# A change to a kernel

A Trainium2 kernel in raw Bass. Each change is traced through the code before it is run; then its result is given, and at the end why.

## The inputs

From the reference program:

~~~python
kernel_name = 'mk_xattn_ffn_d2_seqx_r4_28ab5e'
~~~

The reference program's inputs, by name, type and shape:

~~~text
x: float32 [4, 512, 256]
ctx_1024: float32 [4, 512, 256]
L0_xattn_Wq: float32 [256, 256]
L0_xattn_bq: float32 [256]
L0_xattn_Wk: float32 [256, 256]
L0_xattn_bk: float32 [256]
L0_xattn_Wv: float32 [256, 256]
L0_xattn_bv: float32 [256]
L0_xattn_Er: float32 [512, 16]
L0_ffn_ln1_w: float32 [256]
L0_ffn_ln1_b: float32 [256]
L0_ffn_ln2_w: float32 [256]
L0_ffn_ln2_b: float32 [256]
L0_ffn_Wqkv: float32 [256, 768]
L0_ffn_bqkv: float32 [768]
L0_ffn_Wo: float32 [256, 256]
L0_ffn_bo: float32 [256]
L0_ffn_gate_W: float32 [256, 8]
L0_ffn_fc1_w: float32 [8, 1024, 256]
L0_ffn_fc1_b: float32 [8, 1024]
L0_ffn_fc2_w: float32 [8, 256, 1024]
L0_ffn_fc2_b: float32 [8, 256]
L1_xattn_Wq: float32 [256, 16, 64]
L1_xattn_bq: float32 [16, 64]
L1_xattn_Wk: float32 [256, 16, 64]
L1_xattn_bk: float32 [16, 64]
L1_xattn_Wv: float32 [256, 16, 64]
L1_xattn_bv: float32 [16, 64]
L1_xattn_Wo: float32 [16, 64, 256]
L1_xattn_bo: float32 [256]
L1_ffn_router_w: float32 [16, 256]
L1_ffn_router_b: float32 [16]
L1_ffn_expert_w: float32 [16, 256, 256]
~~~

## The kernel

This version passes the check below. Parts that the changes do not touch are left out, as marked.

~~~python
from contextlib import ExitStack
import concourse.bass as bass
from concourse import mybir
ALU = mybir.AluOpType
ACT = mybir.ActivationFunctionType
AX = mybir.AxisListType
F32 = mybir.dt.float32
F32R = mybir.dt.float32r
BF16 = mybir.dt.bfloat16
I32 = mybir.dt.int32
P = 128
D = 256
DK = D // P
B, S = 4, 512
T = B * S
TB = T // P
RT = S // P
H0, DH0 = 16, 16
HG = P // DH0
HH = H0 // HG
IT = P // HG
# ... lines 22 to 25 left out
H1, DH1 = 16, 64
HP = H1 // 2
IT1 = P // 2
VW1 = DH1 + 1
# ... lines 30 to 51 left out
COLS = {}
# ... lines 53 to 55 left out
    COLS[_name] = _at
    _at += _n
NCOLS = _at
def build(nc, A, out):
    with ExitStack() as ctx:
        sem = lambda name: ctx.enter_context(nc.semaphore(name))
        base = nc.sbuf_base + 31 & ~31
        at = [base]
# ... lines 64 to 79 left out
        NT = place("NT", [P, DK, T], F32)
# ... lines 81 to 87 left out
        KT = place("KT", [P, HH, T], F32, rKT)
# ... lines 89 to 93 left out
        QB = place("QB", [P, HH, S, HG], F32, rQB)
# ... lines 95 to 129 left out
        W1 = place("W1", [P, 3, DK, H1 * DH1], F32, rR1)
        WO1 = place("WO1", [P, 8, D], F32, rR1 + 24 * KB)
        CTb = place("CTb", [P, DK, S], F32, rKT)
        K1hi = place("K1hi", [P, HP, S], F32R, rQB)
        K1lo = place("K1lo", [P, HP, S], F32R, rWF)
        O1 = place("O1", [P, RT, H1 * DH1], F32, rQB + 16 * KB)
        V1 = place("V1", [P, RT, H1, VW1], F32, rVE)
        QBhi = [place(f"QBhi{i}", [P, S, 2], F32R, rPT + 4 * KB * i) for i in range(2)]
        QBlo = [place(f"QBlo{i}", [P, S, 2], F32R, rKT + 8 * KB + 4 * KB * i) for i in range(2)]
        q1hi = place("q1hi", [P, S], F32R, rPT + 24 * KB)
        q1lo = place("q1lo", [P, S], F32R, rPT + 26 * KB)
        PT1 = [place(f"PTb{i}", [P, RT, 2 * P], F32, rPT + 8 * KB + 4 * KB * i) for i in range(2)]
        O1T = [place(f"O1T{i}", [P, 8, P], F32, rPT + 16 * KB + 4 * KB * i) for i in range(2)]
        rows1 = place("rows1", [P, H1 * DH1 + D], F32, rW0)
# ... lines 144 to 157 left out
        cols = place("cols", [P, NCOLS], F32)
# ... lines 159 to 172 left out
        gB = place("gB", [P, TB], F32)
        gC = place("gC", [P, TB], F32)
        gT = place("gT", [E0, TB, P], F32, rQS)
        PS = [ctx.enter_context(nc.psum_tensor(f"PS{i}", [P, 512], F32)) for i in range(8)]
        SC, TR, OB, G = PS[0:3], PS[3:5], PS[5], PS[6:8]
# ... lines 178 to 184 stand in the diff
        g_full = [sem(f"g_full{i}") for i in range(2)]
# ... lines 186 to 203 stand in the diff
            return G[i]
        def wrote(ins, name, j):
            ins.then_inc(g_full[slot(name, j)[0]], 1)
        def bank_for_read(eng, name, j, b=0, per=0):
            i, k = slot(name, j, b, per)
            eng.wait_ge(g_full[i], k + 1)
            return G[i]
        def has_read(ins, name, j):
            ins.then_inc(g_free[slot(name, j)[0]], 1)
        def wait_stored(eng, name, j, b=0, per=0):
            i, k = slot(name, j, b, per)
            eng.wait_ge(g_free[i], k + 1)
        def wait_all_stored(eng, name):
# ... lines 217 to 222 stand in the diff
            def __init__(self, tag):
                self.sc = sem(tag + "_scores")
                self.nm = sem(tag + "_negmax")
                self.ex = sem(tag + "_exp")
                self.tr = sem(tag + "_transposed")
# ... lines 228 to 255 left out
        s_khi = sem("a1_keys_high")
# ... lines 257 to 266 left out
        def _(sp):
            sp.dma_start(CT0[:], A["ctxT"].rearrange("(k p) t -> p k t", p=P)).then_inc(ld["ctx0"], 16)
            for i, w in enumerate(("wq0T", "wk0T", "wv0T")):
                sp.dma_start(W0[:, i], A[w].rearrange("(k p) n -> p k n", p=P)).then_inc(ld["w0"], 16)
            for dst, src in ((cols[:], A["cols"]), (idf[:], A["ident"]), (hm4[:], A["hm4"]), (hm8[:], A["hm8"]),
                             (sel_f[:], A["sel"]), (mask_f[:], A["maskc"])):
                sp.dma_start(dst, src).then_inc(ld["const"], 16)
            for i, r in enumerate(("bv0", "bvf", "bof")):
                sp.dma_start(rows0[:, i], A[r].partition_broadcast(P)).then_inc(ld["const"], 16)
            sp.dma_start(X[:], A["x"].rearrange("(t p) d -> p t d", p=P)).then_inc(ld["x"], 16)
            sp.wait_ge(s_er0, 1)
            for g in range(HG):
                sp.dma_start(ErS[DH0 * g:DH0 * g + DH0, g:g + S], A["ErT"]).then_inc(ld["er"], 16)
# ... lines 280 to 283 left out
            sp.dma_start(WF[:], A["wqkv"].rearrange("(k p) n -> p k n", p=P)).then_inc(ld["wf"], 16)
            sp.dma_start(WO[:], A["wo"].rearrange("(k p) n -> p k n", p=P)).then_inc(ld["wf"], 16)
            sp.dma_start(GW[:], A["gate_w"].rearrange("(k p) n -> p k n", p=P)).then_inc(ld["late"], 16)
            sp.dma_start(RW[:], A["rwT"].rearrange("(k p) n -> p k n", p=P)).then_inc(ld["late"], 16)
            sp.dma_start(fc2b[:], A["fc2b"]).then_inc(ld["late"], 16)
            sp.dma_start(rb_row[:], A["rb"].partition_broadcast(P)).then_inc(ld["late"], 16)
            sp.dma_start(B1[:], A["fc1b"]).then_inc(ld["late"], 16)
            def expert_weights(e):
                sp.dma_start(EW[:, e, 0:DK * F0].rearrange("p (k f) -> p k f", k=DK),
                             A["fc1T"][e].rearrange("(k p) f -> p k f", p=P)).then_inc(ld["ew"], 16)
                sp.dma_start(EW[:, e, DK * F0:].rearrange("p (k d) -> p k d", k=FK),
                             A["fc2T"][e].rearrange("(k p) d -> p k d", p=P)).then_inc(ld["ew"], 16)
            sp.wait_ge(atf.sc, B * NUA)
            for e in (0, 1, 2):
                expert_weights(e)
            sp.wait_ge(atf.pv, B * NG)
            for e in (6, 7):
                expert_weights(e)
            wait_all_stored(sp, "ont")
            expert_weights(4)
            wait_all_stored(sp, "wo")
            sp.dma_start(rconst[:], A["rconst"]).then_inc(ld["route"], 16)
            sp.dma_start(rtab[:], A["rtab"]).then_inc(ld["route"], 16)
# ... lines 307 to 309 left out
            wait_stored(sp, "rt0", 0)
            expert_weights(5)
            def load_tokens(j, s):
                sp.dma_start(xin[s][:], xs[bass.ds(j * P, P), :]).then_inc(s_xin[s], 16)
            def store_outputs(j, s):
                sp.wait_ge(s_e["ys"], j + 1)
                sp.dma_start(ys[bass.ds(j * P, P), :], ysb[s][:]).then_inc(s_yst[s], 16)
# ... lines 317 to 327 left out
            with sp.Fori(1, NT0 // 2 - 1) as jp:
                for s in range(2):
                    moe0_tile(2 * jp + s, s)
            moe0_tile(NT0 - 2, 0, last=True)
            moe0_tile(NT0 - 1, 1, last=True)
            store_outputs(NT0 - 1, 1)
            def context(b):
# ... lines 335 to 352 stand in the diff
                    sp.dma_start(WE[:, k, e0:e1], A["we"][e0:e1, k * P:k * P + P, :].rearrange("e p n -> p e n"))\
                        .then_inc(ld[name], 16)
            sp.wait_ge(s_m1, TB * E1 + 2 * TB)
            for i in range(4):
                sp.dma_start(out.rearrange("(t p) d -> p t d", p=P)[:, 4 * i:4 * i + 4], X[:, 4 * i:4 * i + 4])\
# ... lines 358 to 360 left out
        def _(pool):
# ... lines 362 to 364 left out
            pool.wait_ge(ld["const"], 16 * 9)
            for tb in range(TB):
                pool.wait_ge(ln_sem[1]["nrm"], tb + 1)
                nc.gpsimd.tensor_tensor(Hs[:, tb], Hs[:, tb], rows0[:, 2], ALU.add).then_inc(s_hb, 1)
            for tb in range(TB):
                wait_stored(pool, "wo", tb)
                nc.gpsimd.tensor_tensor(X[:, tb], X[:, tb], Hs[:, tb], ALU.add).then_inc(s_xh, 1)
            pool.wait_ge(s_xz, 16 * (NT0 // 8))
            pool.wait_ge(s_e["idx"], 2)
            for tb in range(TB):
                for i in range(TOP0):
                    pool.indirect_dma_start(xs, bass.IndirectOffsetOnAxis(pos[i][:, tb:tb + 1], 0), NM[:, tb, :],
# ... lines 377 to 379 left out
            for tb in range(TB):
                for i in range(TOP0):
                    pool.indirect_dma_start(YP[i][:, tb, :], None, ys,
                                            bass.IndirectOffsetOnAxis(pos[i][:, tb:tb + 1], 0))\
                        .then_inc(s_yp[tb // 4], 16)
            pool.wait_ge(ld["rows1"], 32)
            for tb in range(TB):
                pool.wait_ge(ln_sem[3]["nrm"], tb + 1)
                nc.gpsimd.tensor_tensor(X[:, tb], X[:, tb], rows1[:, H1 * DH1:], ALU.add).then_inc(s_xb, 1)
            for tb in range(TB):
                wait_stored(pool, "ln4", tb)
                t = slice(tb * P, tb * P + P)
                nc.gpsimd.tensor_tensor(NTlo[:, :, t], NT[:, :, t], NThi[:].bitcast(F32)[:, :, t], ALU.subtract)\
                    .then_inc(s_lo, 1)
        @block.tensor
        def _(pe):
            mm = nc.tensor.matmul
            def project(bank, w, src, n, m=P):
                for k in range(DK):
                    last = mm(bank[0:m, 0:n], w(k), src(k), start=(k == 0), stop=(k == DK - 1))
                return last
            def keys_values(name, wk, wv, src_k, src_v):
                for hh in range(HH):
                    for b in range(B):
                        j = hh * B + b
                        bank = bank_for_write(pe, name, j)
                        wrote(project(bank, lambda k: wk(k, hh), lambda k: src_k(k, b), S), name, j)
                for tb in range(TB):
                    j = 8 + tb
                    bank = bank_for_write(pe, name, j)
                    wrote(project(bank, lambda k: src_v(k, tb), wv, D), name, j)
            def ln_transposes(t, name, src):
                for tb in range(TB):
                    bank = bank_for_write(pe, name, tb)
# ... lines 414 to 417 left out
            def queries0(name, hh, b, w):
                per, j = HH * (1 + HG if name == "q0" else 1), hh * (1 + HG if name == "q0" else 1)
                bank = bank_for_write(pe, name, j, b, per)
                wrote(project(bank, lambda k: w(k, hh), lambda k: NT[:, k, bass.ds(b * S, S)], S), name, j)
            def repeat0(hh, b, h):
                per, j = HH * (1 + HG), hh * (1 + HG) + 1 + h
                if h == 0:
                    pe.wait_ge(s_qhi, b * HH + hh + 1)
                    wait_stored(pe, "q0", j - 1, b, per)
# ... lines 427 to 438 left out
            def attention0(a, b, rel, last):
                def scores(n):
# ... lines 441 to 449 left out
                    for i in range(tiles):
# ... lines 451 to 454 left out
                        ins = mm(SC[n % 3][:, o:o + w], QB[:, hh, t * IT:t * IT + IT, :].rearrange("p i h -> p (i h)"),
                                 KT[:, hh, bass.ds(b * S, w)], start=False, stop=not rel, skip_group_check=True)
                        for u in range(2 if rel else 0):
                            e = S - 1 - IT * t - 8 * u
                            ins = mm(SC[n % 3][64 * u:64 * u + 64, o:o + w],
                                     RB[:, hh, 2 * t + u].rearrange("p i h -> p (i h)"),
                                     ErS[:, e:e + w], start=False, stop=(u == 1), skip_group_check=True)
                    ins.then_inc(a.sc, 1)
                def transposes(n):
# ... lines 464 to 467 left out
                    for c in range(r + 1):
                        for i in range(tiles):
                            o = i * P * (r + 1) + c * P
                            ins = nc.tensor.transpose(TR[n % 2][:, (c * tiles + i) * P:(c * tiles + i + 1) * P],
                                                      Pb[:, n % 4, o:o + P], idf[:])
                    ins.then_inc(a.tr, 1)
                def values(g, h):
# ... lines 475 to 479 left out
                    for c in range(r + 1):
                        lhsT = PT[r % 2][:, c].rearrange("p s (i h) -> p (s i) h", h=HG)[:, :, h]
                        rhs = VE[:, bass.ds(b * RT + c, 1), hh * HG + h, :]
                        ins = mm(OB[:, h * VW0:h * VW0 + VW0], lhsT, rhs,
                                 start=(c == 0), stop=(c == r), skip_group_check=True)
                    if h == HG - 1:
                        ins.then_inc(a.pv, 1)
# ... lines 487 to 496 left out
            pe.wait_ge(ld["ctx0"], 16)
            pe.wait_ge(ld["w0"], 48)
            keys_values("kv0", lambda k, hh: W0[:, 1, k, hh * P:hh * P + P], lambda k: W0[:, 2, k, :],
                        lambda k, b: CT0[:, k, b * S:b * S + S], lambda k, tb: CT0[:, k, tb * P:tb * P + P])
            pe.wait_ge(ld["const"], 16 * 9)
            ln_transposes(0, "ln0", lambda tb: nrm[:, tb % 4])
            pe.wait_ge(ld["er"], 16 * HG)
# ... lines 504 to 511 left out
            pe.wait_ge(ld["wf"], 32)
# ... lines 513 to 519 left out
            for tb in range(TB):
                bank = bank_for_write(pe, "ont", tb)
                pe.wait_ge(atf.mu, NG * (tb // RT) + NG - tb % RT)
# ... lines 523 to 525 left out
            for tb in range(TB):
                bank = bank_for_write(pe, "wo", tb)
                wait_stored(pe, "ont", tb)
                wrote(project(bank, lambda k: NT[:, k, tb * P:tb * P + P], lambda k: WO[:, k, :], D), "wo", tb)
            ln_transposes(2, "ln2", lambda tb: NM[:, tb])
            pe.wait_ge(ld["late"], 80)
            wait_all_stored(pe, "ln2")
# ... lines 533 to 538 left out
            pe.wait_ge(ld["route"], 32)
# ... lines 540 to 547 left out
            wrote(last, "rank", 0)
            pe.wait_ge(s_gate, 1)
            for i in range(4):
                bank = bank_for_write(pe, "gt", i)
                for q in range(4):
                    last = nc.tensor.transpose(bank[0:E0, q * P:q * P + P], gat[:, i * 4 + q, 0:E0], idf[:])
                wrote(last, "gt", i)
            wait_all_stored(pe, "gt")
# ... lines 556 to 564 left out
            def expert_of(j):
                return pe.value_load(te[0:1, bass.ds(j, 1)])
            def down(j, e):
                pe.wait_ge(s_e["hT"], j + 1)
                for f in range(FK):
                    o = DK * F0 + f * D
                    last = mm(PS[5][:, 0:D], hT[:, f, :], EW[:, bass.ds(e, 1), o:o + D].rearrange("p e d -> p (e d)"),
                              start=(f == 0), stop=(f == FK - 1))
                last.then_inc(s_e["yp"], 1)
            def moe0_tile(j, s, xin_count, first=False, last=False):
# ... lines 575 to 577 left out
                for hf in range(2):
                    for k in range(DK):
                        o = k * F0 + hf * 512
                        ins = mm(PS[1 + hf][:], xT[:, k, :],
                                 EW[:, bass.ds(e, 1), o:o + 512].rearrange("p e f -> p (e f)"),
                                 start=(k == 0), stop=(k == DK - 1))
                    ins.then_inc(s_e["f"], 1)
                if not last:
                    tokens(1 - s, xin_count)
                if not first:
                    if not isinstance(j, int) or j >= 2:
                        pe.wait_ge(s_e["ys"], j - 1)
                    down(j - 1, e_last)
                for hf in range(2):
                    pe.wait_ge(s_e["hS"], 2 * j + 1 + hf)
                    for q in range(4):
                        f = hf * 4 + q
                        ins = nc.tensor.transpose(PS[3 + hf][:, q * P:q * P + P], hS[:, f * P:f * P + P], idf[:])
                    ins.then_inc(s_e["tr"], 1)
            pe.wait_ge(s_e["x"], TB)
            pe.wait_ge(s_e["te"], 1)
            pe.wait_ge(ld["ew"], 32 * E0)
            tokens(0, 16)
            moe0_tile(0, 0, 16, first=True)
            moe0_tile(1, 1, 32)
            with pe.Fori(1, NT0 // 2 - 1) as jp:
                for s in range(2):
                    moe0_tile(2 * jp + s, s, 16 * jp + 16 + 16 * s)
            moe0_tile(NT0 - 2, 0, 16 * (NT0 // 2))
            moe0_tile(NT0 - 1, 1, 0, last=True)
# ... lines 608 to 636 stand in the diff
                        ins = mm(SC[n % 3][:], q[p % 2][:, it * IT1:it * IT1 + IT1, :].rearrange("p i h -> p (i h)"),
                                 keys[:, p, :], start=(k == 0), stop=(k == 2))
                    ins.then_inc(at1.sc, 1)
                def transposes(n):
                    pe.wait_ge(at1.ex, b * 64 + n + 1)
                    if n >= 2:
                        pe.wait_ge(at1.pt, b * 64 + n - 1)
                    for c in range(RT):
# ... lines 645 to 647 left out
                def values(g):
                    p, r = divmod(g, 4)
                    pe.wait_ge(at1.pt, b * 64 + 2 * g + 2)
                    if g:
                        pe.wait_ge(at1.mu, b * 32 + g)
                    for h in range(2):
                        for c in range(RT):
                            lhsT = PT1[g % 2][:, c].rearrange("p (i h) -> p i h", h=2)[:, :, h]
# ... lines 656 to 663 stand in the diff
                        if n % 8 == 1 and n < 56:
                            queries(n // 8 + 1)
                        scores(n)
                    if 2 <= n < 66:
# ... lines 668 to 689 stand in the diff
            for tb in range(TB):
                for k in range(DK):
                    last = mm(bank[:, tb * E1:tb * E1 + E1], NT[:, k, tb * P:tb * P + P], RW[:, k, :],
                              start=(k == 0), stop=(k == DK - 1), skip_group_check=True)
            wrote(last, "rt1", 0)
            with pe.Fori(0, E1 // 4) as eq:
# ... lines 696 to 709 left out
        def _(act):
            af = nc.scalar.activation
            def ln_part(t, name, w=None, bcol=None, transposed=True, split=False):
                act.wait_ge(ln_sem[t]["var"], 1)
                af(sd[:], mv[:, :, 1], ACT.Sqrt, bias=eps_c[:, 0:1]).then_inc(ln_sem[t]["sd"], 1)
                for tb in range(TB if transposed else 0):
                    bank = bank_for_read(act, name, tb)
                    if split:
                        af(NThi[:, :, tb * P:tb * P + P], bank[:, 0:D].rearrange("p (k q) -> p k q", k=DK), ACT.Copy)
                    for k in range(DK):
                        if w is None:
                            last = af(NT[:, k, tb * P:tb * P + P], bank[:, k * P:k * P + P], ACT.Identity)
                        else:
                            last = af(NT[:, k, tb * P:tb * P + P], bank[:, k * P:k * P + P], ACT.Identity,
                                      scale=cols[:, w + k:w + k + 1], bias=cols[:, bcol + k:bcol + k + 1])
                    has_read(last, name, tb)
            def keys(name, bcol):
                for hh in range(HH):
                    for b in range(B):
                        bank = bank_for_read(act, name, hh * B + b)
                        ins = af(KT[:, hh, b * S:b * S + S], bank[:], ACT.Identity,
                                 bias=cols[:, bcol + hh:bcol + hh + 1])
                        has_read(ins, name, hh * B + b)
            def high_parts(hh, b):
                per, j = HH * (1 + HG), hh * (1 + HG)
                bank = bank_for_read(act, "q0", j, b, per)
                wait_stored(act, "q0", j - 1, b, per)
                af(qhi[:], bank[:], ACT.Identity, bias=cols[:, COLS["bq0"] + hh:COLS["bq0"] + hh + 1])\
                    .then_inc(s_qhi, 1)
            def attention0(a, b, rel, last):
                for n in range(NUA + 2):
                    if n < NUA:
# ... lines 742 to 750 left out
                        for i in range(tiles):
                            c = n % 4 * 4 + i
                            ins = af(Pb[:, n % 4, i * w:i * w + w], SC[n % 3][:, i * w:i * w + w], ACT.Exp,
                                     bias=nm[:, c:c + 1])
                        ins.then_inc(a.ex, 1)
# ... lines 756 to 765 left out
            act.wait_ge(ld["const"], 16 * 9)
            keys("kv0", COLS["bk0"])
            act.wait_ge(s_eps, 1)
            ln_part(0, "ln0")
            high_parts(0, 0)
            with act.Fori(0, B - 1) as b:
                attention0(at0, b, True, False)
            attention0(at0, B - 1, True, True)
            ln_part("h", None, transposed=False)
            ln_part(1, "ln1", COLS["ln1w"], COLS["ln1b"])
            keys("kvf", COLS["bqkv"] + 2)
            with act.Fori(0, B - 1) as b:
                attention0(atf, b, False, False)
            attention0(atf, B - 1, False, True)
            for tb in range(TB):
                bank = bank_for_read(act, "ont", tb)
                has_read(af(NT[:, :, tb * P:tb * P + P], bank[:, 0:D].rearrange("p (k q) -> p k q", k=DK),
                            ACT.Copy), "ont", tb)
            ln_part(2, "ln2", COLS["ln2w"], COLS["ln2b"])
            act.wait_ge(s_rt["in0"], 1)
            af(lg2[:, :, 0:E0], lg2[:, :, 0:E0], ACT.Exp).then_inc(s_rt["exp0"], 1)
            for i in range(4):
                bank = bank_for_read(act, "gt", i)
                has_read(af(gT[:, i * 4:i * 4 + 4, :], bank[0:E0, :].rearrange("p (q c) -> p q c", q=4), ACT.Copy),
                         "gt", i)
            def tokens(j):
                act.wait_ge(s_e["xt"], j + 1)
                for k in range(DK):
                    w, bcol = COLS["ln2w"] + k, COLS["ln2b"] + k
                    last = af(xT[:, k, :], PS[0][:, k * P:k * P + P], ACT.Identity, scale=cols[:, w:w + 1],
                              bias=cols[:, bcol:bcol + 1])
                last.then_inc(s_e["xT"], 1)
            def moe0_tile(j, s, last=False):
# ... lines 799 to 801 left out
                for f in range(FK):
                    if f % 4 == 0:
                        act.wait_ge(s_e["tr"], 2 * j + 1 + f // 4)
                    ins = af(hT[:, f, :], PS[3 + f // 4][:, f % 4 * P:f % 4 * P + P], ACT.Gelu,
                             bias=b1c[s][:, f:f + 1])
                ins.then_inc(s_e["hT"], 1)
            tokens(0)
            moe0_tile(0, 0)
            moe0_tile(1, 1)
            with act.Fori(1, NT0 // 2 - 1) as jp:
                for s in range(2):
# ... lines 813 to 824 stand in the diff
                        if n >= 4:
                            act.wait_ge(at1.tr, b * 64 + n - 3)
                        af(Pb[:, n % 4, :], SC[n % 3][:], ACT.Exp, bias=nm[:, n % 4 * 4:n % 4 * 4 + 1])\
                            .then_inc(at1.ex, 1)
                    if n >= 2:
                        m = n - 2
                        g = m // 2
                        act.wait_ge(at1.tr, b * 64 + m + 1)
                        if m % 2 == 0 and g >= 2:
# ... lines 834 to 845 stand in the diff
        @block.vector
        def _(dve):
            v = nc.vector
            done = [0]
            def link(ins):
                done[0] += 1
                ins.then_inc(chain, 1)
                dve.wait_ge(chain, done[0])
            def ln_part(t, name, src, dst, ready=None):
                for tb in range(TB):
                    if ready:
                        ready(tb)
                    last = v.bn_stats(st[:, tb, :], src(tb))
                link(last)
                for tb in range(TB):
                    last = v.bn_aggr(mv[:, tb, :], st[:, tb, :])
                last.then_inc(ln_sem[t]["var"], 1)
                dve.wait_ge(ln_sem[t]["sd"], 1)
                link(v.reciprocal(rstd[:], sd[:]))
                for tb in range(TB):
                    if name and tb >= 4:
                        i, k = slot(name, tb - 4)
                        dve.wait_ge(g_full[i], k + 1)
                    v.tensor_scalar(dst(tb), src(tb), mv[:, tb, 0:1], rstd[:, tb:tb + 1], ALU.subtract, ALU.mult)\
                        .then_inc(ln_sem[t]["nrm"], 1)
            def values(name, row):
                for tb in range(TB):
                    bank = bank_for_read(dve, name, 8 + tb)
                    has_read(v.tensor_tensor(VE[:, tb, :, 0:DH0], bank[:, 0:D].rearrange("p (h d) -> p h d", d=DH0),
                                             rows0[:, row].rearrange("p (h d) -> p h d", d=DH0), ALU.add),
                             name, 8 + tb)
            def spread(out, bank, bcol, mask):
                n, m = out.shape[1], out.shape[2]
                return v.scalar_tensor_tensor(out, bank.unsqueeze(2).to_broadcast([P, n, m]),
                                              cols[:, bcol:bcol + 1], mask[:].unsqueeze(1).to_broadcast([P, n, m]),
                                              ALU.add, ALU.mult)
            def spread0(name, bcol, hh, b, part, parts):
                per, j = HH * (1 + HG if name == "q0" else 1), hh * (1 + HG if name == "q0" else 1)
                bank = bank_for_read(dve, name, j, b, per)
                if name == "q0":
                    dve.wait_ge(s_qhi, b * HH + hh + 1)
                n = S // parts
                ins = spread(QB[:, hh, part * n:part * n + n], bank[:, part * n:part * n + n], bcol + hh, hm4)
                if name == "qf" and part == parts - 1:
                    has_read(ins, name, j)
            def low_parts(hh, b):
                per, j = HH * (1 + HG), hh * (1 + HG)
                bank = bank_for_read(dve, "q0", j, b, per)
                bq = COLS["bq0"] + hh
                has_read(v.scalar_tensor_tensor(qlo[:], bank[:], cols[:, bq:bq + 1], qhi[:].bitcast(F32),
                                                ALU.add, ALU.subtract), "q0", j)
            def spread_repeated(hh, b, h):
                per, j = HH * (1 + HG), hh * (1 + HG) + 1 + h
                bank = bank_for_read(dve, "q0", j, b, per)
                has_read(v.tensor_tensor(RB[:, hh, :, :, h], bank[:].rearrange("p (a g) -> p a g", g=8),
                                         hm4[:].unsqueeze(1).to_broadcast([P, S // 8, 8]), ALU.mult), "q0", j)
# ... lines 902 to 913 left out
            def negmax(a, b, n, per, tiles, w):
                dve.wait_ge(a.sc, b * per + n + 1)
                if n >= 4:
                    dve.wait_ge(a.ex, b * per + n - 3)
# ... lines 918 to 920 left out
            def normalised(a, dst, heads, width, g, b, per):
                dve.wait_ge(a.pv, b * per + g + 1)
                if g:
                    dve.wait_ge(a.mu, b * per + g)
                o = OB[:, 0:heads * width].rearrange("p (h w) -> p h w", w=width)
                v.reciprocal(rec[:, 0:heads], o[:, :, width - 1]).then_inc(a.rc, 1)
                dve.wait_ge(a.rc, b * per + g + 1)
# ... lines 928 to 930 left out
            def attention0(a, b, to_x, last):
                def output(g):
                    hh, r = GROUPS[g]
                    off = (b * RT + r) * D + hh * P
                    if to_x:
# ... lines 936 to 940 left out
                        v.tensor_tensor(x, x, tmp[:], ALU.add).then_inc(a.o, 1)
# ... lines 942 to 955 left out
            dve.wait_ge(ld["const"], 16 * 9)
# ... lines 957 to 970 left out
            dve.wait_ge(at0.o, NG * B)
# ... lines 972 to 982 left out
                has_read(v.tensor_tensor(Hs[:, tb], bank[:, 0:D], Hs[:, tb], ALU.add), "wo", tb)
            ln_part(2, None, lambda tb: Hs[:, tb], lambda tb: NM[:, tb],
                    ready=lambda tb: wait_stored(dve, "wo", tb))
# ... lines 986 to 997 left out
            ins = v.tensor_copy(lg[:, :, 0:E0], bank[:, 0:TB * E0].rearrange("p (t e) -> p t e", e=E0))
            has_read(ins, "rt0", 0)
            wait_stored(dve, "rt0", 0)
# ... lines 1001 to 1008 left out
            v.tensor_tensor(lg2[:, :, 0:E0], lg[:, :, 0:E0], over(gA[:], E0), ALU.subtract).then_inc(s_rt["in0"], 1)
# ... lines 1010 to 1017 left out
            dve.wait_ge(ld["route"], 32)
            bank = bank_for_read(dve, "rank", 0)
            has_read(v.tensor_copy(rk[:], bank[:, 0:(TB + 1) * E0].rearrange("p (t e) -> p t e", e=E0)), "rank", 0)
            wait_stored(dve, "rank", 0)
            link(v.tensor_tensor(lg2[:, 0:E0, 0:TB], rk[:, TB, :].unsqueeze(2).to_broadcast([P, E0, TB]),
                                 k128.unsqueeze(1).to_broadcast([P, E0, TB]), ALU.is_gt))
            link(v.tensor_reduce(tiles[:], lg2[:, 0:E0, 0:TB], AX.X, ALU.add))
            link(v.tensor_tensor(lg2[:, 0:E0, 0:E0], tiles[:].unsqueeze(1).to_broadcast([P, E0, E0]), upto, ALU.mult))
            link(v.tensor_reduce(ends[:], lg2[:, 0:E0, 0:E0], AX.X, ALU.add))
            link(v.tensor_tensor(diff[:], ends[:], tiles[:], ALU.subtract))
            link(v.tensor_scalar(starts[:], diff[:], float(P), 1.0, ALU.mult, ALU.add))
            link(v.tensor_tensor(rk[:, 0:TB, :], rk[:, 0:TB, :], starts[:].unsqueeze(1).to_broadcast([P, TB, E0]),
                                 ALU.add))
            link(v.tensor_tensor(rk[:, 0:TB, :], rk[:, 0:TB, :], msk[:, 0:TB, :], ALU.mult))
            link(v.tensor_reduce(pos_f[0][:], rk[:, 0:TB, :], AX.X, ALU.max))
            link(v.tensor_reduce(gA[:], rk[:, 0:TB, :], AX.X, ALU.add))
            link(v.tensor_tensor(pos_f[1][:], gA[:], pos_f[0][:], ALU.subtract))
            for i in range(TOP0):
                v.tensor_scalar(pos[i][:], pos_f[i][:], 1.0, None, ALU.subtract).then_inc(s_e["idx"], 1)
            for i in range(TOP0):
                link(v.tensor_tensor(lg2[:, :, 0:E0], rk[:, 0:TB, :], over(pos_f[i][:], E0), ALU.is_equal))
                link(v.tensor_tensor(lg2[:, :, 0:E0], lg2[:, :, 0:E0], gat[:, :, 0:E0], ALU.mult))
                link(v.tensor_reduce(gpair[i][:], lg2[:, :, 0:E0], AX.X, ALU.add))
            each = jtab.unsqueeze(2).to_broadcast([P, NT0, E0])
            link(v.tensor_tensor(pick[:], ends[:].unsqueeze(1).to_broadcast([P, NT0, E0]), each, ALU.is_le))
            link(v.tensor_reduce(te_f[:], pick[:], AX.X, ALU.add))
# ... lines 1044 to 1047 left out
            dve.wait_ge(ld["late"], 80)
            for f in range(FK):
                link(v.tensor_tensor(prod[:], pick[:], B1[:, f, :].unsqueeze(1).to_broadcast([P, NT0, E0]), ALU.mult))
                link(v.tensor_reduce(B1t[:, :, f], prod[:], AX.X, ALU.add))
            for tb in range(TB):
                dve.wait_ge(s_e["y"], tb + 1)
                dve.wait_ge(s_xh, tb + 1)
                v.tensor_tensor(X[:, tb], PS[2 + tb % 4][:, 0:D], X[:, tb], ALU.add).then_inc(s_e["x"], 1)
# ... lines 1056 to 1060 left out
            def moe0_tile(j, s, stored, first=False):
                if not isinstance(j, int) or j >= 2:
                    dve.wait_ge(s_e["hT"], j - 1)
                v.tensor_scalar(b1c[s][:], B1t[:].rearrange("p j f -> p (j f)")[:, bass.ds(j * FK, FK)], 0.0, None,
                                ALU.add).then_inc(s_e["b1"], 1)
                for hf in range(2):
                    dve.wait_ge(s_e["f"], 2 * j + 1 + hf)
                    if not first and hf == 0:
                        dve.wait_ge(s_e["tr"], 2 * j)
                    v.tensor_copy(hS[:, hf * 512:hf * 512 + 512], PS[1 + hf][:]).then_inc(s_e["hS"], 1)
                if not first:
                    outputs(j - 1, 1 - s, stored)
            dve.wait_ge(s_e["x"], TB)
            moe0_tile(0, 0, None, first=True)
            moe0_tile(1, 1, None)
            moe0_tile(2, 0, None)
            moe0_tile(3, 1, 16)
            with dve.Fori(2, NT0 // 2) as jp:
# ... lines 1079 to 1112 stand in the diff
                    if step == 1:
                        v.scalar_tensor_tensor(q1lo[:], bank[:], bias, q1hi[:].bitcast(F32), ALU.add, ALU.subtract)\
                            .then_inc(s_q1, 1)
                        return
                    part, out = (q1hi, QBhi[p % 2]) if step < 4 else (q1lo, QBlo[p % 2])
                    n = S // 2
                    at = step % 2 * n
                    ins = v.tensor_tensor(out[:, at:at + n, :],
# ... lines 1121 to 1127 stand in the diff
                for step in range(6):
                    queries(0, step)
                for n in range(64):
                    negmax(at1, b, n, 64, 1, S)
                    if 1 <= n % 8 < 7 and n < 56:
                        queries(n // 8 + 1, n % 8 - 1)
                    if n >= 6 and n % 2 == 0:
                        output((n - 6) // 2)
# ... lines 1136 to 1146 stand in the diff
                w = WE[:, :, bass.ds(2 * pair, 2), :].rearrange("p k e n -> p k (e n)")
                v.tensor_scalar(WEhi[i][:], w, 1.0, None, ALU.mult).then_inc(s_wh, 1)
                dve.wait_ge(s_wh, pair + 1)
                v.scalar_tensor_tensor(WElo[i][:], w, 1.0, WEhi[i][:].bitcast(F32), ALU.mult, ALU.subtract)\
                    .then_inc(s_ws, 1)
            dve.wait_ge(ld["we0"], 16 * DK)
            split_weights(0, 0)
            bank = bank_for_read(dve, "rt1", 0)
            has_read(v.tensor_tensor(lg[:, :, 0:E1], bank[:, 0:TB * E1].rearrange("p (t e) -> p t e", e=E1),
                                     rb_row[:].unsqueeze(1).to_broadcast([P, TB, E1]), ALU.add), "rt1", 0)
            wait_stored(dve, "rt1", 0)
            link(v.tensor_reduce(gA[:], lg[:, :, 0:E1], AX.X, ALU.max))
            v.tensor_tensor(lg2[:, :, 0:E1], lg[:, :, 0:E1], over(gA[:], E1), ALU.subtract).then_inc(s_rt["in1"], 1)
            dve.wait_ge(s_rt["exp1"], 1)
            link(v.tensor_reduce(gA[:], lg2[:, :, 0:E1], AX.X, ALU.add))
# ... lines 1162 to 1165 left out
            link(v.tensor_reduce(gA[:], gat[:], AX.X, ALU.add))
            link(v.tensor_scalar(gA[:], gA[:], EPS, None, ALU.add))
            link(v.reciprocal(gB[:], gA[:]))
            link(v.tensor_tensor(gat[:], gat[:], over(gB[:], E1), ALU.mult))
            link(v.tensor_reduce(gC[:], gat[:], AX.X, ALU.add))
# ... lines 1171 to 1174 left out
            for tb in range(TB):
                v.tensor_scalar(X[:, tb], X[:, tb], gC[:, tb:tb + 1], None, ALU.add).then_inc(s_m1, 2)
            gat_flat = gat[:].rearrange("p t e -> p (t e)")
            def turn(eq, i, last=False):
                for tb, o in SUMS:
# ... lines 1180 to 1184 left out
                    v.scalar_tensor_tensor(X[:, tb], PS[tb % 8][:, o * D:o * D + D],
                                           gat_flat[:, bass.ds(4 * eq + 2 * i + tb * E1 + o, 1)], X[:, tb],
                                           ALU.mult, ALU.add).then_inc(s_m1, 1)
                    if (tb, o) == (2, 0) and not last:
                        split_weights(eq * 2 + i + 1, 1 - i)
            dve.wait_ge(ld["we"], 16 * DK)
            with dve.Fori(0, E1 // 4 - 1) as eq:
                for i in range(2):
                    turn(eq, i)
            turn(E1 // 4 - 1, 0)
            turn(E1 // 4 - 1, 1, last=True)
def kernel(**inputs):
# ... lines 1197 to 1202 left out
    packed = np.concatenate([
        col(x["L0_xattn_bq"], 2), col(x["L0_xattn_bk"], 2), col(x["L0_ffn_ln1_w"], 2), col(x["L0_ffn_ln1_b"], 2),
        col(x["L0_ffn_ln2_w"], 2), col(x["L0_ffn_ln2_b"], 2), col(x["L0_ffn_bqkv"], 6),
        col(x["L1_xattn_bq"], HP), col(x["L1_xattn_bk"], HP)], axis=1)
# ... lines 1207 to 1233 left out
    given, A = {}, {}
    for name, a in arrays.items():
        a = np.ascontiguousarray(a)
        given[f"in_{name}"] = a
        A[name] = nc.dram_tensor(f"in_{name}", a.shape, mybir.dt.from_np(a.dtype), kind="ExternalInput").ap()
# ... lines 1239 to 1242 left out
~~~

## The check

Each version is built for the chip and then run in the instruction-level simulator with its race detector on. The run must end, and the outputs must be finite and agree with the reference within bounds. A version can fail by a data race, a semaphore race, a deadlock, NaN or inf, wrong values, a read of memory that it has not written, or a refusal by the build. The simulator fills memory that was never written with NaN and refuses most reads of bytes that still belong to an earlier tile.

## Change 1, to the kernel above

~~~diff
--- before.py
+++ after.py
@@ -178,7 +178,7 @@
         xs = nc.dram_tensor("pair_tokens", (NT0 * P, D), F32, kind="Internal").ap()
         ys = nc.dram_tensor("pair_outputs", (NT0 * P, D), F32, kind="Internal").ap()
         ld = {k: sem("ld_" + k) for k in
-              ("ctx0", "w0", "const", "x", "er", "wf", "late", "route", "ew", "w1", "ctx1", "rows1", "we0", "we")}
+              ("ctx0", "w0", "const", "x", "er", "wf", "late", "route", "ew", "w1kv", "w1", "ctx1", "rows1", "we0", "we")}
         s_er0 = sem("s_er0")
         s_init = sem("s_init")
         s_eps = sem("s_eps")
@@ -186,18 +186,22 @@
         g_free = [sem(f"g_free{i}") for i in range(2)]
         chain = sem("dve_chain")
         s_out = sem("s_out")
-        PER1 = 16 + HP + 3 * RT
-        WO_AT = 16 + HP
+        KV1 = HP + 2 * RT
+        PER1 = HP + KV1 + 3 * RT
         USE, N_USE = {}, {}
         n_use = 0
         for name, n in [("kv0", 24), ("ln0", TB), ("q0", B * 2 * (1 + HG)), ("ln1", TB), ("kvf", 24), ("qf", 2 * B),
-                        ("ont", TB), ("wo", TB), ("ln2", TB), ("rt0", 1), ("rank", 1), ("gt", 4), ("ln3", TB),
-                        ("p1", B * PER1), ("ln4", TB), ("rt1", 1)]:
+                        ("ont", TB), ("wo", TB), ("ln2", TB), ("rt0", 1), ("rank", 1), ("gt", 4), ("kv1", KV1), ("ln3", TB),
+                        ("p1", B * PER1 - KV1), ("ln4", TB), ("rt1", 1)]:
             USE[name], N_USE[name] = n_use, n
             n_use += n
         def slot(name, j, b=0, per=0):
             u = USE[name] + j
             return u % 2, u // 2 + b * (per // 2)
+        def kv1_use(b):
+            return ("kv1", 0, 0, 0) if isinstance(b, int) and b == 0 else ("p1", HP, b - 1, PER1)
+        def wo1_at(final):
+            return HP if final else HP + KV1
         def bank_for_write(eng, name, j, b=0, per=0):
             i, k = slot(name, j, b, per)
             eng.wait_ge(g_free[i], k)
@@ -217,6 +221,9 @@
             u = USE[name] + N_USE[name]
             for i in range(2):
                 eng.wait_ge(g_free[i], (u + 1 - i) // 2)
+        def wait_all_written(eng, name, j, b=0, per=0):
+            i, k = slot(name, j + KV1 - 1, b, per)
+            eng.wait_ge(g_full[i], k + 1)
         ln_sem = {t: {k: sem(f"ln{t}_{k}") for k in ("var", "sd", "nrm")} for t in range(5)}
         ln_sem["h"] = {k: sem(f"lnh_{k}") for k in ("var", "sd", "nrm")}
         class AttnSems:
@@ -335,18 +342,19 @@
                 sp.dma_start(CTb[:], A["ctxT"].rearrange("(k p) t -> p k t", p=P)[:, :, bass.ds(b * S, S)])\
                     .then_inc(ld["ctx1"], 16)
             context(0)
-            for i, w in ((1, "wk1"), (2, "wv1"), (0, "wq1")):
-                sp.dma_start(W1[:, i], A[w].rearrange("(k p) n -> p k n", p=P)).then_inc(ld["w1"], 16)
+            for i, w, name in ((1, "wk1", "w1kv"), (2, "wv1", "w1kv"), (0, "wq1", "w1")):
+                sp.dma_start(W1[:, i], A[w].rearrange("(k p) n -> p k n", p=P)).then_inc(ld[name], 16)
             sp.wait_ge(s_yst[0], 16 * (NT0 // 2))
             sp.wait_ge(s_yst[1], 16 * (NT0 // 2))
             sp.dma_start(rows1[:, 0:H1 * DH1], A["bv1"].partition_broadcast(P)).then_inc(ld["rows1"], 16)
             sp.dma_start(rows1[:, H1 * DH1:], A["bo1"].partition_broadcast(P)).then_inc(ld["rows1"], 16)
             sp.dma_start(WO1[:], A["wo1"].rearrange("(k p) n -> p k n", p=P)).then_inc(ld["w1"], 16)
-            i, k = slot("p1", 15)
-            with sp.Fori(1, B) as b:
-                sp.wait_ge(g_full[i], b * (PER1 // 2) + k + 1 - PER1 // 2)
-                context(b)
-            i, k = slot("p1", B * PER1 - 1)
+            wait_all_written(sp, "kv1", 0)
+            context(1)
+            with sp.Fori(1, B - 1) as b:
+                wait_all_written(sp, "p1", HP, b - 1, PER1)
+                context(b + 1)
+            i, k = slot("p1", B * PER1 - KV1 - 1)
             sp.wait_ge(g_full[i], k + 1)
             for name, e0, e1 in (("we0", 0, 2), ("we", 2, E1)):
                 for k in range(DK):
@@ -608,29 +616,33 @@
             e_last = expert_of(NT0 - 1)
             pe.wait_ge(s_e["ys"], NT0 - 1)
             down(NT0 - 1, e_last)
+            def keys_values1(b):
+                name, at, turn, per = kv1_use(b)
+                pe.wait_ge(ld["ctx1"], b * 16 + 16)
+                for m in range(HP):
+                    bank = bank_for_write(pe, name, at + m, turn, per)
+                    wrote(project(bank, lambda k: W1[:, 1, k, m * P:m * P + P],
+                                  lambda k: CTb[:, k, :], S), name, at + m)
+                for r in range(RT):
+                    for hf in range(2):
+                        j = at + HP + 2 * r + hf
+                        bank = bank_for_write(pe, name, j, turn, per)
+                        wrote(project(bank, lambda k: CTb[:, k, r * P:r * P + P],
+                                      lambda k: W1[:, 2, k, hf * S:hf * S + S], S), name, j)
+            pe.wait_ge(ld["w1kv"], 32)
+            keys_values1(0)
             ln_transposes(3, "ln3", lambda tb: nrm[:, tb % 4])
             wait_all_stored(pe, "ln3")
-            pe.wait_ge(ld["w1"], 64)
-            with pe.Fori(0, B) as b:
-                pe.wait_ge(ld["ctx1"], b * 16 + 16)
-                for m in range(HP):
-                    bank = bank_for_write(pe, "p1", m, b, PER1)
-                    wrote(project(bank, lambda k: W1[:, 1, k, m * P:m * P + P],
-                                  lambda k: CTb[:, k, :], S), "p1", m)
-                for r in range(RT):
-                    for hf in range(2):
-                        j = HP + 2 * r + hf
-                        bank = bank_for_write(pe, "p1", j, b, PER1)
-                        wrote(project(bank, lambda k: CTb[:, k, r * P:r * P + P],
-                                      lambda k: W1[:, 2, k, hf * S:hf * S + S], S), "p1", j)
+            pe.wait_ge(ld["w1"], 32)
+            def attention1(b, final=False):
                 def queries(p):
-                    bank = bank_for_write(pe, "p1", 16 + p, b, PER1)
+                    bank = bank_for_write(pe, "p1", p, b, PER1)
                     wrote(project(bank, lambda k: W1[:, 0, k, p * P:p * P + P],
-                                  lambda k: NT[:, k, bass.ds(b * S, S)], S), "p1", 16 + p)
+                                  lambda k: NT[:, k, bass.ds(b * S, S)], S), "p1", p)
                 def scores(n):
                     p, it = divmod(n, 8)
                     if it == 0:
-                        wait_stored(pe, "p1", 16 + p, b, PER1)
+                        wait_stored(pe, "p1", p, b, PER1)
                     if n >= 3:
                         pe.wait_ge(at1.ex, b * 64 + n - 2)
                     for k, (q, keys) in enumerate(((QBhi, K1hi), (QBhi, K1lo), (QBlo, K1hi))):
@@ -656,8 +668,11 @@
                             last = mm(OB[:, h * VW1:h * VW1 + VW1], lhsT, V1[:, c, 2 * p + h, :],
                                       start=(c == 0), stop=(c == RT - 1), skip_group_check=True)
                     last.then_inc(at1.pv, 1)
-                wait_stored(pe, "p1", 14, b, PER1)
-                wait_stored(pe, "p1", 15, b, PER1)
+                for i in range(2):
+                    if isinstance(b, int) and not b:
+                        wait_stored(pe, "kv1", KV1 - 1 - i)
+                    else:
+                        wait_stored(pe, "p1", HP + KV1 - 1 - i, b - 1, PER1)
                 queries(0)
                 for n in range(64 + 4):
                     if n < 64:
@@ -668,22 +683,28 @@
                         transposes(n - 2)
                     if n >= 5 and (n - 5) % 2 == 0:
                         values((n - 5) // 2)
+                if not final:
+                    keys_values1(b + 1)
                 for r in range(RT):
                     pe.wait_ge(at1.mu, b * 32 + 29 + r)
                     for hf in range(2):
-                        j = WO_AT + 3 * r + hf
+                        j = wo1_at(final) + 3 * r + hf
                         bank = bank_for_write(pe, "p1", j, b, PER1)
                         for k in range(4):
                             kk = hf * 4 + k
                             last = nc.tensor.transpose(bank[:, k * P:k * P + P], O1[:, r, kk * P:kk * P + P], idf[:])
                         wrote(last, "p1", j)
-                    j = WO_AT + 3 * r + 2
+                    j = wo1_at(final) + 3 * r + 2
                     bank = bank_for_write(pe, "p1", j, b, PER1)
                     wait_stored(pe, "p1", j - 2, b, PER1)
                     wait_stored(pe, "p1", j - 1, b, PER1)
                     for k in range(8):
                         last = mm(bank[:, 0:D], O1T[r % 2][:, k, :], WO1[:, k, :], start=(k == 0), stop=(k == 7))
                     wrote(last, "p1", j)
+            attention1(0)
+            with pe.Fori(1, B - 1) as b:
+                attention1(b)
+            attention1(B - 1, final=True)
             ln_transposes(4, "ln4", lambda tb: nrm[:, tb % 4])
             wait_all_stored(pe, "ln4")
             bank = bank_for_write(pe, "rt1", 0)
@@ -813,12 +834,15 @@
                     moe0_tile(2 * jp + s, s)
             moe0_tile(NT0 - 2, 0)
             moe0_tile(NT0 - 1, 1, last=True)
-            ln_part(3, "ln3")
-            with act.Fori(0, B) as b:
+            def keys1(b):
+                name, at, turn, per = kv1_use(b)
                 for m in range(HP):
-                    bank = bank_for_read(act, "p1", m, b, PER1)
+                    bank = bank_for_read(act, name, at + m, turn, per)
                     af(K1hi[:, m, :], bank[:], ACT.Identity,
                        bias=cols[:, COLS["bk1"] + m:COLS["bk1"] + m + 1]).then_inc(s_khi, 1)
+            keys1(0)
+            ln_part(3, "ln3")
+            def attention1(b, final=False):
                 for n in range(64 + 2):
                     if n < 64:
                         act.wait_ge(at1.nm, b * 64 + n + 1)
@@ -834,12 +858,18 @@
                             act.wait_ge(at1.pv, b * 32 + g - 1)
                         af(PT1[g % 2][:, :, (m % 2) * P:(m % 2) * P + P], TR[m % 2][:].rearrange("p (c q) -> p c q", c=RT),
                            ACT.Copy).then_inc(at1.pt, 1)
+                if not final:
+                    keys1(b + 1)
                 for r in range(RT):
                     for hf in range(2):
-                        j = WO_AT + 3 * r + hf
+                        j = wo1_at(final) + 3 * r + hf
                         bank = bank_for_read(act, "p1", j, b, PER1)
                         has_read(af(O1T[r % 2][:, hf * 4:hf * 4 + 4, :], bank[:].rearrange("p (k q) -> p k q", k=4),
                                     ACT.Copy), "p1", j)
+            attention1(0)
+            with act.Fori(1, B - 1) as b:
+                attention1(b)
+            attention1(B - 1, final=True)
             ln_part(4, "ln4", split=True)
             act.wait_ge(s_rt["in1"], 1)
             af(lg2[:, :, 0:E1], lg2[:, :, 0:E1], ACT.Exp).then_inc(s_rt["exp1"], 1)
@@ -1079,34 +1109,38 @@
                 for s in range(2):
                     moe0_tile(2 * jp + s, s, 16 * jp - 16 + 16 * s)
             outputs(NT0 - 1, 1, 16 * (NT0 // 2) - 16)
+            def keys_values1(b):
+                name, at, turn, per = kv1_use(b)
+                for m in range(HP):
+                    bank = bank_for_read(dve, name, at + m, turn, per)
+                    dve.wait_ge(s_khi, b * HP + m + 1)
+                    has_read(v.scalar_tensor_tensor(K1lo[:, m, :], bank[:], cols[:, COLS["bk1"] + m:COLS["bk1"] + m + 1],
+                                                    K1hi[:].bitcast(F32)[:, m, :], ALU.add, ALU.subtract),
+                             name, at + m)
+                for r in range(RT):
+                    for hf in range(2):
+                        j = at + HP + 2 * r + hf
+                        bank = bank_for_read(dve, name, j, turn, per)
+                        has_read(v.tensor_tensor(V1[:, r, hf * 8:hf * 8 + 8, 0:DH1],
+                                                 bank[:].rearrange("p (h d) -> p h d", d=DH1),
+                                                 rows1[:, hf * S:hf * S + S].rearrange("p (h d) -> p h d", d=DH1),
+                                                 ALU.add), name, j)
+            link(v.memset(V1[:, :, :, DH1:VW1], 1.0))
+            dve.wait_ge(ld["rows1"], 32)
+            keys_values1(0)
             for tb in range(TB):
                 dve.wait_ge(s_yp[tb // 4], 8 * 16)
                 for i in range(TOP0):
                     link(v.scalar_tensor_tensor(X[:, tb], YP[i][:, tb, :], gpair[i][:, tb:tb + 1], X[:, tb],
                                                 ALU.mult, ALU.add))
             ln_part(3, "ln3", lambda tb: X[:, tb], lambda tb: nrm[:, tb % 4])
-            link(v.memset(V1[:, :, :, DH1:VW1], 1.0))
-            dve.wait_ge(ld["rows1"], 32)
-            with dve.Fori(0, B) as b:
-                for m in range(HP):
-                    bank = bank_for_read(dve, "p1", m, b, PER1)
-                    dve.wait_ge(s_khi, b * HP + m + 1)
-                    has_read(v.scalar_tensor_tensor(K1lo[:, m, :], bank[:], cols[:, COLS["bk1"] + m:COLS["bk1"] + m + 1],
-                                                    K1hi[:].bitcast(F32)[:, m, :], ALU.add, ALU.subtract), "p1", m)
-                for r in range(RT):
-                    for hf in range(2):
-                        j = HP + 2 * r + hf
-                        bank = bank_for_read(dve, "p1", j, b, PER1)
-                        has_read(v.tensor_tensor(V1[:, r, hf * 8:hf * 8 + 8, 0:DH1],
-                                                 bank[:].rearrange("p (h d) -> p h d", d=DH1),
-                                                 rows1[:, hf * S:hf * S + S].rearrange("p (h d) -> p h d", d=DH1),
-                                                 ALU.add), "p1", j)
+            def attention1(b, final=False):
                 def queries(p, step):
-                    bank = bank_for_read(dve, "p1", 16 + p, b, PER1)
+                    bank = bank_for_read(dve, "p1", p, b, PER1)
                     bias = cols[:, COLS["bq1"] + p:COLS["bq1"] + p + 1]
                     if step == 0:
                         if p:
-                            wait_stored(dve, "p1", 16 + p - 1, b, PER1)
+                            wait_stored(dve, "p1", p - 1, b, PER1)
                         v.tensor_scalar(q1hi[:], bank[:], bias, None, ALU.add).then_inc(s_q1, 1)
                         return
                     dve.wait_ge(s_q1, b * (2 * HP) + 2 * p + (1 if step == 1 else 2))
@@ -1121,7 +1155,7 @@
                                           part[:].bitcast(F32)[:, at:at + n].unsqueeze(2).to_broadcast([P, n, 2]),
                                           hm8[:].unsqueeze(1).to_broadcast([P, n, 2]), ALU.mult)
                     if step == 5:
-                        has_read(ins, "p1", 16 + p)
+                        has_read(ins, "p1", p)
                 def output(g):
                     p, r = divmod(g, 4)
                     normalised(at1, O1[:, r, p * P:p * P + P], 2, VW1, g, b, 32)
@@ -1136,11 +1170,17 @@
                 for g in range(29, 32):
                     output(g)
                 dve.wait_ge(at1.mu, b * 32 + 32)
+                if not final:
+                    keys_values1(b + 1)
                 for r in range(RT):
-                    bank = bank_for_read(dve, "p1", WO_AT + 3 * r + 2, b, PER1)
+                    bank = bank_for_read(dve, "p1", wo1_at(final) + 3 * r + 2, b, PER1)
                     dve.wait_ge(s_xb, TB)
                     x = X[:].rearrange("p t d -> p (t d)")[:, bass.ds((b * RT + r) * D, D)]
-                    has_read(v.tensor_tensor(x, bank[:, 0:D], x, ALU.add), "p1", WO_AT + 3 * r + 2)
+                    has_read(v.tensor_tensor(x, bank[:, 0:D], x, ALU.add), "p1", wo1_at(final) + 3 * r + 2)
+            attention1(0)
+            with dve.Fori(1, B - 1) as b:
+                attention1(b)
+            attention1(B - 1, final=True)
             wait_all_stored(dve, "p1")
             ln_part(4, "ln4", lambda tb: X[:, tb], lambda tb: nrm[:, tb % 4])
             def split_weights(pair, i):
~~~

### Trace

1. Hunks in order.
 - `ld` gains `"w1kv"`.
 - `KV1 = HP + 2 * RT` and `PER1` are redefined, a use `"kv1"` is inserted before `"ln3"`, and `"p1"` becomes `B * PER1 - KV1`.
 - New helpers are `kv1_use`, `wo1_at` and `wait_all_written`.
 - SP: the W1 loads are split over two semaphores, and the CTb reloads are re-timed.
 - PE, ACT and DVE: batch 0 keys and values move before ln3. Those of batch b+1 move between attention b and its output projection. The loop over B is peeled into 0, 1..2 and 3.
 - DVE: the V1 ones memset and the rows1 wait move before the YP combination.

2. Constants. HP = 8 and RT = 4, so KV1 = 16 and PER1 = 8+16+12 = 36, as before (16+8+12). Uses before kv1 are 24+16+72+16+24+8+16+16+16+1+1+4 = 214. So kv1 is at 214, ln3 at 230, p1 at 246 with 144-16 = 128 uses, ln4 at 374 and rt1 at 390. A full batch takes j 0..7 for queries, 8..23 for the next batch's keys and values, and 24..35 for output. The final batch takes 0..7 and 8..19. 3*36+20 = 128, which agrees. `per // 2` is 18, and 36 is even, so bank parity holds from trip to trip.

3. Do the three engines name the same uses? `kv1_use(0)` gives kv1, 0..15. `kv1_use(b + 1)` called from b = 0 gives `("p1", 8, 0, 36)`. A loop trip b = 1 gives turn 1, and b = 2 gives turn 2. Batch 3 is the last with keys, and `final=True` skips any further call. PE, ACT and DVE all place the call after the attention loop and before the `wo1_at(final)` part. The per-bank order of uses is therefore the same everywhere.

4. SP. `wait_all_written(sp, "kv1", 0)` has j = 15 and u = 229, so it waits `g_full[1]` >= 115. That is the last value projection of batch 0; PE matmuls complete in program order, so bank 0 is covered. CTb is then free for `context(1)`. Trip b = 1 waits p1 j = 23 turn 0, which is u = 269, k = 134: keys of batch 1 are done and context(2) loads. Trip b = 2 waits turn 1 (k = 152) and loads context(3). Four contexts meet PE's `ld["ctx1"]` waits of 16, 32, 48 and 64, and each load is issued only after the preceding batch's matmuls. No two loads share the count in flight. The final wait is slot p1 127: u = 373, `g_full[1]` >= 187, the last output projection before WE is loaded.

5. Weight semaphores. `w1kv` receives wk1 and wv1, 32 in all, and PE waits 32 before `keys_values1(0)`. `w1` receives wq1 and WO1, and PE waits 32 before any query or WO1 read. Both are full totals, so completion order between the DMAs does not matter.

6. Can the early batch 0 work deadlock? PE writes kv1 j = 0 once `g_free[0]` >= 107, that is, after the gt uses. ACT runs `keys1(0)` before `ln_part(3, ...)`. DVE waits rows1 >= 32, and then s_khi m+1 and the bank. The rows1 load needs both `s_yst` totals. Those stores need only `s_e["ys"]`, and DVE has issued every `outputs` by then. Next DVE combines YP and runs ln3, whose transposes on PE follow. Each engine has the order kv1 then ln3, so no cycle forms.

7. Steady state. PE's `keys_values1(b + 1)` follows `values(31)`, issued at n = 67, and all scores. Every PE read of K1hi, K1lo and V1 therefore completes before the first new key bank signals. ACT overwrites K1hi only after `bank_for_read`, and DVE does the same for K1lo and V1. DVE reads K1hi after s_khi (b+1)*8+m+1. Does ACT overwrite K1hi while DVE still reads the older one? DVE's `has_read` feeds PE's later bank write, which ACT waits for, so no.

8. Start of attention b. For b = 0, PE waits stored kv1 15 and 14. Otherwise it waits p1 23 and 22 of turn b-1, including b = 3 with turn 2. Both banks are covered, and DVE's earlier increments lie beneath those counts. K1hi is covered through s_khi. The ones column of V1 is linked before any value write.

9. Output projection after the new keys. O1 of batch b is transposed after mu b*32+29+r. The next write of O1 needs `at1.pv` of batch b+1, which PE signals after these transposes. O1T[r % 2] at r = 2 is rewritten after PE's r = 2 transposes, which follow the r = 0 matmuls. The first output bank, j = 24, needs the value read of j = 22, and DVE has placed it earlier. q1hi at p = 0 of the next batch follows a g_full wait that traces back through PE to the old step 5.

10. s_q1, at1.nm, at1.ex, at1.tr, at1.pt, at1.pv and at1.mu keep their `b * per` formulas, and b runs 0, 1, 2, 3. `wait_all_stored(dve, "p1")` resolves to 187 on each bank, equal to all uses through 373. PSUM conflicts: kv1 uses G = PS[6:8], while the MoE uses PS[0] to PS[5]. In each key bank, ACT reads before DVE via s_khi, and PE rewrites after `has_read`.

11. The riskiest place is moved lifetime. K1hi (rQB, 16 KiB), K1lo (rWF, 16 KiB) and V1 (rVE) are now written before DVE has read YP and gpair. Does YP, gpair, pos or ysb lie over them? The matmul readers of EW are finished: `down(NT0 - 1, e_last)` precedes kv1 on PE, and `outputs` precedes the memset on DVE. The placement lines for YP, gpair, pos and ysb are left out, so overlap can be neither shown nor excluded. In particular the pool's gathers into YP have no order with ACT's K1hi writes except through disjoint addresses. The V1 memset also precedes the `ld["rows1"]` wait, so it has no order with the last ysb store.

12. Operands are unchanged in kind: fp32 PSUM reads by ACT and DVE, one PSUM input each, and the same shapes. One more semaphore is small beside the 256 on the core, of which some are reserved.

13. Weighing. All printed counts, banks and reuse orders close. The riskiest new access is `keys1(0)` writing K1hi at rQB while YP may be in flight. PE order through `down(NT0 - 1, e_last)` closes it for EW, but only unseen placement closes it for YP. The forecast is a pass. Should it fail, an unordered overlap with YP or a neighbour would be met first, as a data race.

Verdict before the run: it passes the check (chance of passing: 71 in 100).

### Result

The version passed the check.

## Why change 1 passed

A near version failed with a data race:

~~~text
PsumBankConflict: PSUM bank conflict (core 0): DVE READ(PS7) and the earlier PE WRITE(PS7) both use PSUM bank 7, partitions 0-31, and nothing orders them: the earlier instruction is PE instruction #6297 and engine DVE is only synchronized with PE instructions through #6289.
Prior Instruction I-7098 :  PE Matmult out=[dt.float32@PS7_set+384:[[512, 128], [1, 128]]] in=[dt.float32@idf_134_set:[[128, 128], [1, 128]], dt.float32@O1_110_set+896:[[4096, 128], [1, 128]]] start_tensor_calc=True stop_tensor_calc=True is_transpose=True tile_size=(128, 128) tile_position=(0, 0)  update:S[g_full1]++1
[cut]
~~~

From that version to this one (the hunks that bear on the fault; 6 others are left out):

~~~diff
--- before.py
+++ after.py
@@ -635,5 +635,5 @@
             wait_all_stored(pe, "ln3")
             pe.wait_ge(ld["w1"], 32)
-            def attention1(b, last=False):
+            def attention1(b, final=False):
                 def queries(p):
                     bank = bank_for_write(pe, "p1", p, b, PER1)
@@ -684,10 +684,10 @@
                     if n >= 5 and (n - 5) % 2 == 0:
                         values((n - 5) // 2)
-                if not last:
+                if not final:
                     keys_values1(b + 1)
                 for r in range(RT):
                     pe.wait_ge(at1.mu, b * 32 + 29 + r)
                     for hf in range(2):
-                        j = wo1_at(last) + 3 * r + hf
+                        j = wo1_at(final) + 3 * r + hf
                         bank = bank_for_write(pe, "p1", j, b, PER1)
                         for k in range(4):
@@ -695,5 +695,5 @@
                             last = nc.tensor.transpose(bank[:, k * P:k * P + P], O1[:, r, kk * P:kk * P + P], idf[:])
                         wrote(last, "p1", j)
-                    j = wo1_at(last) + 3 * r + 2
+                    j = wo1_at(final) + 3 * r + 2
                     bank = bank_for_write(pe, "p1", j, b, PER1)
                     wait_stored(pe, "p1", j - 2, b, PER1)
@@ -705,5 +705,5 @@
             with pe.Fori(1, B - 1) as b:
                 attention1(b)
-            attention1(B - 1, last=True)
+            attention1(B - 1, final=True)
             ln_transposes(4, "ln4", lambda tb: nrm[:, tb % 4])
             wait_all_stored(pe, "ln4")
~~~

The fragile place is PE's output part. It must number its bank uses as ACT and DVE do. On PE the loop body assigns `last = nc.tensor.transpose(...)` and then computes `j = wo1_at(final) + 3 * r + 2`. The flag has its own name, so `final` stays False in batches 0 to 2 and j runs 24 to 35.

The near version named the flag `last`. The first transposes still got j = 24. Afterwards `last` held an instruction, which is truthy, so `wo1_at(last)` returned HP: j = 9, not 25. Both are odd uses, so the bank is the same, `PS7`. For batch 0 the wait was `g_free[1]` >= 127 (use 255) instead of 135 (use 271), so DVE's read of the new values in j = 23 no longer held PE back; j = 24 on the other bank had waited only for the read of j = 22.

The message fits: PE's write is `PS7_set+384` from `O1_110_set+896`, which is r = 0, hf = 1, k = 3, and DVE reads PS7. The batch is likely 0. The deciding rule is Python name binding, from the code; the message and the PSUM page supply the rule that accesses to one bank and 32-partition quadrant by two engines must be ordered. ACT and DVE show no such rebinding in the printed lines.

The trace in hindsight. Steps 2, 3 and 9 decided it: 214, 230, 246 and 374 recount correctly, and so do PER1 = 36, 128 uses in p1, and j = 24 waiting for the read of j = 22. 

The trace took `wo1_at(final)` at face value: it never asked whether the flag survives the PE loop that rebinds `last`, which is where the near version broke. Step 11 rested on left-out placement lines for YP, gpair, pos and ysb. The result settles that doubt for the simulator: no race was reported between the early K1hi, K1lo and V1 writes and those buffers. It does not show whether disjoint addresses or an unseen wait kept them apart. The chip was not run.

To carry over. When a loop body becomes a function with a flag parameter, check that no assignment in that body rebinds the flag's name before a later use. Then recompute the slot number on every engine after the first inner pass, since a number too low by an even count keeps the bank and only weakens the wait.
